# A change to a kernel

A Trainium2 kernel in raw Bass. Each change is traced through the code before it is run; then its result is given, and at the end why.

## The inputs

The reference program's inputs, by name, type and shape:

~~~text
x: float32 [16, 128, 256]
ctx_512: float32 [16, 128, 128]
itok_BxS2xS_0_7: int32 [16, 128, 128]
L0_attn_W_Q: float32 [16, 256, 64]
L0_attn_b_Q: float32 [16, 64]
L0_attn_W_K: float32 [16, 256, 64]
L0_attn_b_K: float32 [16, 64]
L0_attn_W_V: float32 [16, 256, 64]
L0_attn_b_V: float32 [16, 64]
L0_attn_W_O: float32 [16, 64, 256]
L0_attn_b_O: float32 [256]
L0_xattn_proj_in: float32 [8, 512, 256]
L0_xattn_proj_out: float32 [8, 256, 512]
L0_ffn_router_w: float32 [256, 16]
L0_ffn_wg_r: float32 [16, 256, 64]
L0_ffn_wu_r: float32 [16, 256, 64]
L0_ffn_wd_r: float32 [16, 64, 256]
L0_ffn_wg_s: float32 [2, 256, 128]
L0_ffn_wu_s: float32 [2, 256, 128]
L0_ffn_wd_s: float32 [2, 128, 256]
L1_attn_Wqkv: float32 [256, 768]
L1_attn_Wproj: float32 [256, 256]
L1_attn_bproj: float32 [256]
L1_xattn_Wq: float32 [256, 256]
L1_xattn_bq: float32 [256]
L1_xattn_Wk: float32 [128, 256]
L1_xattn_bk: float32 [256]
L1_xattn_Wv: float32 [128, 256]
L1_xattn_bv: float32 [256]
L1_xattn_Wo: float32 [256, 256]
L1_xattn_bo: float32 [256]
L1_ffn_gate_w: float32 [8, 256]
L1_ffn_gate_b: float32 [8]
L1_ffn_rms_w: float32 [8]
L1_ffn_w1: float32 [8, 256, 512]
L1_ffn_b1: float32 [8, 512]
L1_ffn_w2: float32 [8, 512, 256]
L1_ffn_b2: float32 [8, 256]
~~~

## The kernel

This version passes the check below. Parts that the changes do not touch are left out, as marked.

~~~python
import math
import concourse.bass as bass
from concourse import mybir
DT = mybir.dt
F32, F32R, BF16, I32 = DT.float32, DT.float32r, DT.bfloat16, DT.int32
ACT = mybir.ActivationFunctionType
ALU = mybir.AluOpType
AX = mybir.AxisListType
P = 128
B, S, D = 16, 128, 256
DC = D // P
GB = 4
NG = B // GB
GT = GB * S
H = 16
QH = 4
NQ = GB * H // QH
E_OUT, E_HID = 8, 512
HC = E_HID // P
R_N, R_MID, SH_HID = 16, 64, 256
# ... lines 21 to 25 left out
HD = 16
# ... lines 27 to 29 left out
class Region:
    def __init__(self, nc, start, size):
        self.nc, self.start, self.at, self.end = nc, start, start, start + size
    def place(self, name, shape, dt):
        size = 1
        for n in shape[1:]:
            size *= n
        size = (size * (2 if dt == BF16 else 4) + 31) // 32 * 32
        t = self.nc.alloc_sbuf_tensor_at(name, shape, dt, offset=self.at)
        self.at += size
        assert self.at <= self.end, (name, self.at - self.start)
        return t
    def again(self):
        return Region(self.nc, self.start, self.end - self.start)
class Stage:
    pass
def router_products(nc, out, xh, xl, w, n):
    both = [w[:, i, :, :].rearrange("p t n -> p (t n)") for i in range(DC)]
    nc.tensor.matmul(out, xh[0], both[0], start=True, stop=False)
    for i in range(DC):
        nc.tensor.matmul(out[:, 0:n], xl[i], w[:, i, 0, :], start=False, stop=False)
    return nc.tensor.matmul(out, xh[1], both[1], start=False, stop=True)
# ... lines 52 to 57 left out
def program(nc, x_in, ctxT_in, itokT_in, w_a1, w_e1i, w_e1o, w_ffn, w_a4, w_a5, w_e6i, w_e6o,
# ... lines 59 to 63 left out
    KB = 1024
    keep = Region(nc, base, 34 * KB)
    r3 = Region(nc, keep.end, 16 * KB)
    r1 = Region(nc, r3.end, 64 * KB)
    r2 = Region(nc, r1.end, nc.sbuf_usable_end - r1.end - 64)
# ... lines 69 to 76 left out
    gates = keep.place("gates", [P, B, E_OUT], F32)
    bq5 = keep.place("bq5", [P, DC], F32)
    rw = keep.place("rw", [P, DC, 2, R_N], F32R)
    gw = keep.place("gw", [P, DC, 2, E_OUT], F32R)
# ... lines 81 to 93 left out
    ps = nc.alloc_psum_tensor("ps", [P, 8, GT], F32)
    def pair(region, name, shape):
        return region.place(name + "_h", shape, F32R), region.place(name + "_l", shape, F32R)
    wA1 = pair(r1, "wA1", [P, 8 * RAW])
    r1b = r1.again()
    FU = (2 * DC + 2) * FC * P // 8
    wF = pair(r1b, "wF", [P, 8 * FU])
    r1c = r1.again()
    n_Qs = r1c.place("nQs", [P, PAIRS, GB, S], F32R)
    a5_at = r1c.at
    wA5 = pair(r1c, "wA5", [P, 1536])
    slots6 = [pair(r1c, f"w6_{i}", [P, 2 * RAW]) for i in range(2)]
    n_XB = r1c.place("nXB", [P, GB, D], F32)
    n_at = r2.end // 32 * 32 - 32 * KB - 2 * GB * H * ZW * 4
    n_end = Region(nc, n_at, r2.end - n_at)
# ... lines 109 to 111 left out
    wA4 = pair(r3, "wA4", [P, 2048])
# ... lines 113 to 118 left out
    b2rows = r3b.place("b2rows", [P, E_OUT, D], F32)
    b2sum = r3b.place("b2sum", [P, D], F32)
    ebase = r3b.place("ebase", [P, GB, E_OUT], F32)
    lgT = r3b.place("lgT", [P, 2, GT], F32)
# ... lines 123 to 154 left out
    wo4 = Region(nc, r3.start + (2048 + 1536) * 4, 2 * KB).place("wo4", [P, DC * D], F32)
    wo5 = Region(nc, a5_at + (1536 + 1024) * 4, 2 * KB).place("wo5", [P, DC * D], F32)
# ... lines 157 to 160 left out
    GW, WT, NGW, NP = 2, 2 * S, B // 2, 2 * B
    W = Stage()
# ... lines 163 to 170 left out
    W.XT = [pair(m, "wXT0", [P, DC, WT]), None]
    W.V[0] = m.place("wV0", [P, GW, H, 64], F32)
    m2_hidden_at = w_slot(1)
    m.at += 8 * KB
# ... lines 175 to 177 left out
    W.zT = pair(m, "wzT", [P, 8, S])
# ... lines 179 to 183 left out
    W.XT[1] = pair(m, "wXT1", [P, DC, WT])
    a1_raw = raw + [Region(nc, m2_hidden_at + 4 * i * KB, 4 * KB).place(f"a1raw{i + 2}", [P, RAW], F32) for i in range(6)]
    a1_loaded = raw_loaded + [sem(f"a1_loaded{i + 2}") for i in range(6)]
    W.s = signals("w", "g_full xt_hi g_evac bq_ready s_full s_max p_exp rec_done p_ready pt_full pt_ready z_full zt_hi zt_ready "
# ... lines 188 to 193 left out
    def w_of_step(p):
# ... lines 195 to 197 left out
        own, later = [("v", (G, j)) for j in range(4)], G + 1 < NGW
        q, key = ([(kind, (G + 1, j)) for j in range(4)] if later else [] for kind in "qk")
        if not later:
            return ([own[0:1], own[1:2], [], own[2:3]], [own[3:4], [], [], []], [[], [], [], []], [[], [], [], []])[k]
        return ([own[0:1], own[1:2], [("x", (G + 1, 0))], own[2:3]],
                [q[0:1], q[1:2], [], q[2:3]],
                [q[3:4], key[0:1], [], key[1:2]],
                [key[2:3], key[3:4], [], own[3:4]])[k]
# ... lines 206 to 219 left out
    def w_sync(sp):
        s = W.s
        for j in range(NG):
            if j >= 2:
                sp.wait_ge(s["gates_done"], (j - 1) * GB * E_OUT)
            load_ctx(sp, j, ctxg1[:, j % 2, :, :].rearrange("p b s -> p (b s)"), W.ctx_loaded[j % 2])
            sp.dma_start(itokg[:, j % 2, :, :].rearrange("p b s -> p (b s)"),
                         itokT_in[:, j * GT:(j + 1) * GT]).then_inc(W.ctx_loaded[j % 2], 16)
    def load_ctx(sp, g, to, done):
        sp.dma_start(to, ctxT_in[:, bass.ds(g * GT, GT)]).then_inc(done, 16)
    def w_pool(pool):
        s = W.s
        for p in range(NP + 6):
# ... lines 233 to 239 left out
            if 0 <= p - 1 < NP:
                pool.wait_ge(s["rec_done"], p)
                for half in range(2):
                    own = W.Pr[:, (p - 1) % 3, half, :, :]
                    scale = W.rec[:, (p - 1) % 3, half * QH:(half + 1) * QH]
                    nc.gpsimd.tensor_tensor(own, own, scale.unsqueeze(2).broadcast_to([P, QH, S]), ALU.mult).then_inc(s["p_ready"], 1)
# ... lines 246 to 249 left out
    def w_tensor(pe, after):
# ... lines 251 to 263 left out
        def project(G, kind, j):
            w, unit = (w_q, 0) if kind == "q" else (w_k, 2)
            xh, xl = W.XT[G % 2]
# ... lines 267 to 277 left out
        def project_v(G, j):
            b, half = divmod(j, 2)
            xh, xl = W.XT[G % 2]
# ... lines 281 to 373 left out
    def w_scalar(act, after):
        s = W.s
        def x_hi(G):
            F = w_fill(G, "x")
            act.wait_ge(s["g_full"], F + 1)
            nc.scalar.activation(W.XT[G % 2][0][:, :, :].rearrange("p a b -> p (a b)"), ps[:, WG0 + F % 2, :],
                                 ACT.Identity).then_inc(s["xt_hi"], 1)
# ... lines 381 to 388 left out
        def transposed_p(n):
            act.wait_ge(s["pt_full"], n + 1)
            nc.scalar.activation(W.PT[:, n % 2, :, :].rearrange("p a b -> p (a b)"), ps[:, WTB[n % 2], :],
                                 ACT.Identity).then_inc(s["pt_ready"], 1)
        def z_hi(p):
            act.wait_ge(s["z_full"], p + 1)
            nc.scalar.activation(W.zT[0][:, p % 2 * 4:p % 2 * 4 + 4, :].rearrange("p a b -> p (a b)"), ps[:, WZB, :],
                                 ACT.Identity).then_inc(s["zt_hi"], 1)
        x_hi(0)
        for k in A1_BY_ACT:
            act.wait_ge(a1_loaded[k], 16)
            nc.scalar.activation(wA1[0][:, k * RAW:(k + 1) * RAW], a1_raw[k][:, :], ACT.Identity).then_inc(split_act, 1)
# ... lines 401 to 420 left out
    def w_vector(v, link, split_first, extra, c2, after):
        s = W.s
        def fill(kind, i):
# ... lines 424 to 426 left out
            if kind == "x":
                v.wait_ge(s["xt_hi"], G + 1)
                xh, xl = (x[:, :, :].rearrange("p a b -> p (a b)") for x in W.XT[G % 2])
                last = nc.vector.tensor_tensor(xl, bank, xh.bitcast(F32), ALU.subtract)
            else:
# ... lines 432 to 440 left out
                else:
# ... lines 442 to 444 left out
                    last = nc.vector.tensor_tensor(W.V[G % 2][:, b, half * 8:(half + 1) * 8, :],
                                                   bank.rearrange("p (h e) -> p h e", h=8),
                                                   bv1[:, half * GT:(half + 1) * GT].rearrange("p (h e) -> p h e", h=8), ALU.add)
# ... lines 448 to 455 left out
        def z_lo(p):
            v.wait_ge(s["zt_hi"], p + 1)
            own = slice(p % 2 * 4, p % 2 * 4 + 4)
            nc.vector.tensor_tensor(W.zT[1][:, own, :].rearrange("p a b -> p (a b)"), ps[:, WZB, :],
                                    W.zT[0][:, own, :].rearrange("p a b -> p (a b)").bitcast(F32), ALU.subtract).then_inc(s["zt_ready"], 1)
        def gates_of(p, part):
# ... lines 462 to 465 left out
            for e in range(4 * u + 2 * part, 4 * u + 2 * part + 2):
                nc.vector.scalar_tensor_tensor(junk[:, :], itokg[:, j % 2, b % GB, :], float(e), ctxg1[:, j % 2, b % GB, :],
                                               ALU.is_equal, ALU.mult, accum_out=gates[:, b, e:e + 1]).then_inc(s["gates_done"], 1)
                v.wait_ge(s["gates_done"], b * E_OUT + e + 1)
# ... lines 470 to 518 left out
            for kind, i in w_following(p):
                if kind == "w":
                    split_unit(v, c2.first, i, cut(c2.slot0, i * RAW, RAW), RAW)
                elif kind == "x":
                    mix_transposed_x(v, c2, i)
                else:
                    after["u"](0, i)
        for b in range(B):
            if 2 * b + 5 >= NP + 5:
                norm_a(b)
                norm_b(b)
        v.wait_ge(s["x_done"], B)
    NU = 2 * NG * HC
    NG_STEPS = 13
    def mix_setup(tag, gelu, win, wout, first, pair0, per):
        c = Stage()
# ... lines 535 to 545 stand in the diff
            c.t1 = r3b.place(tag + "t1", [P, B], F32)
            c.t2 = r3b.place(tag + "t2", [P, B], F32)
            c.b1 = r3b.place(tag + "b1", [P, 2, HC], F32)
        else:
            c.slots = [pair(m, f"{tag}w{i}", [P, 2 * RAW]) for i in range(2)]
            c.slot0 = [Region(nc, r1.start + at * KB, 8 * KB).place(f"{tag}w{at}", [P, 2 * RAW], F32R) for at in (8, 40)]
        c.end, c.n = m.at, [0]
        c.s = signals(tag, "g_full xt_hi g_evac u_full hi_ready lo_ready d_full comb_done ln_var rstd_ready x_done "
                           "logits lt_taken lg_back lg_taken ex_ready step b1_ready b2_step half_full")
        return c
    M2 = mix_setup("m2", False, w_e1i, w_e1o, U_E0, U_PAIR, 6)
    M6 = mix_setup("m6", True, w_e6i, w_e6o, U_E6, U_PAIR6, 4)
    def load_unit(sp, base, k, src, ncols):
        sp.wait_ge(prep_done, base + (k - 1))
        sp.dma_start(raw[k % 2][:, 0:ncols], src).then_inc(raw_loaded[k % 2], 16)
    def split_unit(v, base, k, w, ncols, on=nc.vector, quarter=None, whole=None):
# ... lines 562 to 568 left out
        if whole is not None:
# ... lines 570 to 583 left out
    def mix_sync(sp, c):
        with sp.Fori(0, E_OUT // 2) as i:
            base = i * c.per + c.pair0
            odd, even = i * 2 + 1, (i * 2 + 2) % E_OUT
            load_unit(sp, base, 0, c.win[bass.ds(odd, 1)].rearrange("a p n -> (a p) n"), RAW)
            load_unit(sp, base, 1, c.wout[bass.ds(odd, 1)].rearrange("a p n -> (a p) n"), RAW)
            if not c.gelu:
# ... lines 591 to 595 left out
    def mix_order(c):
        start = [] if c.gelu else [("d", 0), ("d", 1)]
        beside = {7: [("b", 1), ("g", (1, 0))], 9: [("g", (1, 1))], 13: [("g", (2, 2))], 17: [("g", (3, 2))]} if c.gelu else {}
        for u in range(M_EARLY, NU):
# ... lines 600 to 602 left out
            if c.gelu and u == 6:
                start.append(("l", NG - 1))
            start.append(("d", u - 2))
            if u == 5:
                start += [("x", 6), ("x", 7)]
            start += beside.get(u, [])
            if u % HC == 2 and u >= HC + 2 and (c.gelu or u != HC + 2):
                start.append(("c", u // HC - 1))
            elif u == 2 * HC and not c.gelu:
                start.append(("c", 0))
        return start
    def mix_x_bank(c, k):
        return 5 if c.gelu and k < M_EARLY_X else 4 + k % 2
    def mix_tensor_parts(pe, c):
        def transposed_x(k):
            g, ch = divmod(k, DC)
            if ch == 0:
                pe.wait_ge(*((N.s["x_done"], (NG + g + 1) * GB) if c.gelu else (W.s["x_done"], (g + 1) * GB)))
            if k < 2 and not c.gelu:
                pe.wait_ge(W.s["g_evac"], w_fill(NGW - 1, "v", 2 + k) + 1)
            if c.gelu and k == 0:
                pe.wait_ge(N.s["g_evac"], n_filled(NGG - 1, NF - 1))
                pe.wait_ge(N.s["z_ready"], NSEQS - GB)
            if c.gelu and k == 4:
                pe.wait_ge(c.s["lg_taken"], 1)
            elif c.gelu and k == 7:
                pe.wait_ge(c.s["lt_taken"], NG - 1)
            pe.wait_ge(c.s["g_evac"], k + (2 if c.gelu and k < M_EARLY_X else 1))
            for j in range(GB):
# ... lines 632 to 646 stand in the diff
                last = nc.tensor.transpose(ps[:, 5, j * 2 * E_OUT:(j + 1) * 2 * E_OUT],
                                           lgT[0:2 * E_OUT, j // GB, j % GB * S:(j % GB + 1) * S], ident[0:2 * E_OUT, 0:2 * E_OUT])
            last.then_inc(c.s["lg_back"], 1)
        def up(i, u):
            e2, r = divmod(u, NG * HC)
            g, ch = divmod(r, HC)
            first = type(i) is int
            if first and ch == 0 and e2 == 0:
                pe.wait_ge(c.s["g_evac"], (g + 1) * DC + 2)
            if first and u < 2 and not c.gelu:
                pe.wait_ge(W.s["p_exp"], 2 * NP - 1 + u)
            if first and u == 0:
                pe.wait_ge(prep_done, c.first + 1)
            elif r == 0:
                pe.wait_ge(prep_done, i * c.per + (c.pair0 + 2 * e2))
            slot = c.slot0 if first and e2 == 0 else c.slots[e2]
            wh, wl = (t[:, 0:RAW].rearrange("p (k n) -> p k n", k=DC) for t in slot)
# ... lines 664 to 670 stand in the diff
            q, ch = divmod(u, HC)
            if type(i) is int and u == 0:
                pe.wait_ge(prep_done, c.pair0)
            pe.wait_ge(c.s["lo_ready"], i * NU + u + 3)
            if ch == 0:
                pe.wait_ge(c.s["comb_done"], i * (2 * B) + GB * (q + 1))
            slot = c.slot0 if type(i) is int and e2 == 0 else c.slots[e2]
            wh, wl = (t[:, RAW:2 * RAW].rearrange("p (k n) -> p k n", k=HC) for t in slot)
            for j in range(GB):
                acc = ps[:, (2, 6)[q % 2] + j // 2, (j % 2) * D:(j % 2 + 1) * D]
                last = split3(nc, acc, c.hT[0][:, ch, j * S:(j + 1) * S], c.hT[1][:, ch, j * S:(j + 1) * S],
                              wh[:, ch, :], wl[:, ch, :], ch == 0 and j % 2 == 0, ch == HC - 1 and j % 2 == 1,
                              skip_group_check=True)
                if halves and j % 2 == 1:
                    last.then_inc(c.s["half_full"], 1)
            if ch == HC - 1 and not halves:
                last.then_inc(c.s["d_full"], 1)
        return {"x": transposed_x, "l": logits, "b": logits_back, "u": up, "d": down}
    def mix_tensor(pe, c, parts, between=None):
        for kind, k in mix_order(c):
            if kind in "xlb":
                parts[kind](k)
            elif kind in "ud":
                parts[kind](0, k)
        up, down = parts["u"], parts["d"]
        with pe.Fori(1, E_OUT // 2) as i:
            for u in range(NU):
# ... lines 698 to 706 stand in the diff
            e2, ch = u // (NG * HC), u % HC
            if c.gelu and u == 0:
                act.wait_ge(c.s["b1_ready"], i + 1)
            act.wait_ge(c.s["u_full"], i * NU + u + 1)
            if c.gelu:
                bias = c.b1[:, e2, ch:ch + 1]
                nc.scalar.activation(c.h32[:, u % 2, :], ps[:, u % 2, :], ACT.Gelu, bias=bias)
                nc.scalar.activation(c.hT[0][:, ch, :], ps[:, u % 2, :], ACT.Gelu, bias=bias).then_inc(c.s["hi_ready"], 1)
            else:
                nc.scalar.activation(c.hT[0][:, ch, :], ps[:, u % 2, :], ACT.Relu).then_inc(c.s["hi_ready"], 1)
# ... lines 717 to 723 stand in the diff
        for kind, k in mix_order(c):
            if kind == "x":
                parts["x"](k)
            elif kind == "u":
                hidden(0, k)
        with act.Fori(1, E_OUT // 2) as i:
            for u in range(NU):
                hidden(i, u)
    def mix_pool(pool, c):
        if c.gelu:
            gate_root(pool, c, 1)
            pool.wait_ge(c.s["b2_step"], 4)
            pool.wait_ge(c.s["step"], NG_STEPS + 8)
            for g in range(2, NG):
                own = slice(g * GB, (g + 1) * GB)
                nc.gpsimd.tensor_tensor(c.ex[:, own, :], ebase[:, :, :], c.lg[:, own, :], ALU.pow).then_inc(c.s["ex_ready"], 1)
        groups = [slice(g * GB, (g + 1) * GB) for g in range(NG)]
        if c.gelu:
            groups[NG - 1:] = [slice(B - GB, B - 2), slice(B - 2, B)]
        for g, own in enumerate(groups):
            pool.wait_ge(c.s["ln_var"], g + 1)
            nc.gpsimd.tensor_tensor(rstd[:, own], veps[:, own], mhalf[:, own], ALU.pow).then_inc(c.s["rstd_ready"], 1)
    def gate_root(pool, c, half):
        own = slice(half * 8, half * 8 + 8)
        pool.wait_ge(c.s["step"], half * NG_STEPS + 4)
        nc.gpsimd.tensor_tensor(c.t2[:, own], c.t1[:, own], mhalf[:, own], ALU.pow).then_inc(c.s["rstd_ready"], 1)
# ... lines 750 to 757 left out
    def copy_logits(v, c, g):
        v.wait_ge(c.s["logits"], g + 1)
        nc.vector.tensor_copy(lgT[0:2 * E_OUT, g % 2, :], ps[0:2 * E_OUT, 5, :]).then_inc(c.s["lt_taken"], 1)
    def take_logits(v, c, half):
        v.wait_ge(c.s["lg_back"], half + 1)
        nc.vector.reduce_sum(c.ex[:, half * 8:half * 8 + 8, :],
                             ps[:, 5, 0:2 * GB * 2 * E_OUT].rearrange("p (b t e) -> p b e t", b=2 * GB, t=2), AX.X).then_inc(c.s["lg_taken"], 1)
    def gate_scale(v, c, at, part):
# ... lines 766 to 770 left out
        own = slice(at * GB, (at + 1) * GB) if part == 2 and at >= 2 else slice(at * 8, at * 8 + 8)
        lg, ex, t1, t2 = c.lg[:, own, :], c.ex[:, own, :], c.t1[:, own], c.t2[:, own]
        n_own = own.stop - own.start
        def over(t):
            return t.unsqueeze(2).broadcast_to([P, n_own, E_OUT])
        def across(row):
            return row.unsqueeze(1).broadcast_to([P, n_own, row.shape[1]])
        if part == 0:
# ... lines 779 to 783 left out
            step(nc.vector.tensor_scalar(t1, t1, 1.0 / E_OUT, 2.0 ** -23, ALU.mult, ALU.add))
        elif part == 1:
            v.wait_ge(c.s["rstd_ready"], half + 1)
            step(nc.vector.tensor_tensor(lg, lg, over(t2), ALU.mult))
            step(nc.vector.tensor_tensor(lg, lg, across(row_rms), ALU.mult))
            step(nc.vector.reduce_max(t1, lg, AX.X))
            step(nc.vector.tensor_tensor(lg, lg, over(t1), ALU.subtract))
            assert c.n[0] == half * NG_STEPS + 8
        else:
            v.wait_ge(c.s["ex_ready"], at if at >= 2 else 1)
            step(nc.vector.reduce_sum(t1, ex, AX.X))
            step(nc.vector.reciprocal(t2, t1))
            step(nc.vector.tensor_scalar(t1, t2, 1e-6, None, ALU.add))
            step(nc.vector.reciprocal(t1, t1))
            step(nc.vector.tensor_tensor(ng[:, own], t1, t2, ALU.mult))
    def mix_vector_start(v, c):
        v.sem_inc(c.s["g_evac"], 2)
        v.sem_inc(c.s["lo_ready"], 2)
        v.sem_inc(c.s["comb_done"], (1 if c.gelu else 2) * GB)
# ... lines 803 to 809 stand in the diff
            nc.vector.tensor_scalar(c.b1[:, :, :].rearrange("p a b -> p (a b)"), col_b1[:, bass.ds(i * (2 * HC), 2 * HC)],
                                    1.0, None, ALU.mult).then_inc(c.s["b1_ready"], 1)
    def mix_vector_parts(v, c):
        def hidden(i, u):
            ch = u % HC
            v.wait_ge(c.s["hi_ready"], i * NU + u + 1)
            if c.gelu:
                last = nc.vector.tensor_tensor(c.hT[1][:, ch, :], c.h32[:, u % 2, :], c.hT[0][:, ch, :].bitcast(F32), ALU.subtract)
            else:
                last = nc.vector.scalar_tensor_tensor(c.hT[1][:, ch, :], ps[:, u % 2, :], 0.0,
                                                      c.hT[0][:, ch, :].bitcast(F32), ALU.max, ALU.subtract)
            last.then_inc(c.s["lo_ready"], 1)
        def weights(i, u):
            base = i * c.per + c.pair0
            if u in (3, 5):
                k = (u - 3) // 2
                split_unit(v, base, k, cut(c.slots[1], k * RAW, RAW), RAW)
            if u in (8, 12) and not c.gelu:
# ... lines 828 to 833 left out
    def mix_vector(v, c, parts, beside=None, between=None):
# ... lines 835 to 843 left out
        def combine(i, q):
            e2, g = divmod(q, NG)
            if c.gelu and type(i) is int and i == 0 and e2 == 1:
                add_biases(g)
            v.wait_ge(c.s["d_full"], i * (2 * NG) + q + 1)
            for j in range(GB):
                t = g * GB + j
                gate = ng[:, t:t + 1] if c.gelu else gates[:, t, bass.ds(i * 2 + e2, 1)]
                acc = ps[:, (2, 6)[q % 2] + j // 2, (j % 2) * D:(j % 2 + 1) * D]
                nc.vector.scalar_tensor_tensor(X[:, t, :], acc, gate, X[:, t, :], ALU.mult, ALU.add).then_inc(c.s["comb_done"], 1)
        def stats_of(g):
            seqs = range(g * GB, (g + 1) * GB)
            v.wait_ge(c.s["comb_done"], (E_OUT - 1) * B + (g + 1) * GB + 2 * GB)
            for t in seqs:
                n[0] += 1
                nc.vector.bn_stats(stats[:, t, :], X[:, t, :]).then_inc(c.s["step"], 1)
            v.wait_ge(c.s["step"], n[0])
            for t in seqs:
                n[0] += 1
                nc.vector.bn_aggr(mv[:, t, :], stats[:, t, :]).then_inc(c.s["step"], 1)
            v.wait_ge(c.s["step"], n[0])
            own = slice(g * GB, (g + 1) * GB)
            nc.vector.tensor_scalar(veps[:, own].unsqueeze(2), mv[:, own, 1:2], LN_EPS, None, ALU.add).then_inc(c.s["ln_var"], 1)
        def normalise(g):
            v.wait_ge(c.s["rstd_ready"], g + (3 if c.gelu else 1))
            for t in range(g * GB, (g + 1) * GB):
                nc.vector.tensor_scalar(X[:, t, :], X[:, t, :], mv[:, t, 0:1], rstd[:, t:t + 1],
                                        ALU.subtract, ALU.mult).then_inc(c.s["x_done"], 1)
        for kind, k in mix_order(c):
# ... lines 873 to 883 left out
            elif kind == "c":
                combine(0, k)
        if c.gelu:
# ... lines 887 to 889 left out
        with v.Fori(1, E_OUT // 2 - 1) as i:
            mix_biases(c, i)
            for u in range(NU):
                hidden(i, u)
                if u % HC == 2:
                    combine(i, u // HC - 1)
                weights(i, u)
        i = E_OUT // 2 - 1
        mix_biases(c, i)
        for u in range(NU):
            hidden(i, u)
            q = u // HC - 1
            if u % HC == 2:
                combine(i, q)
                if q >= NG:
                    stats_of(q - NG)
# ... lines 906 to 920 stand in the diff
            v.wait_ge(c.s["half_full"], h + 1)
            for j, t in enumerate(of_half(h)):
                nc.vector.scalar_tensor_tensor(X[:, t, :], ps[:, 6 + h, j * D:(j + 1) * D], ng[:, t:t + 1], X[:, t, :],
                                               ALU.mult, ALU.add).then_inc(c.s["comb_done"], 1)
        def stats_half(h):
            v.wait_ge(c.s["comb_done"], E_OUT * B - GB + 2 * (h + 1) + 2 * GB)
            for t in of_half(h):
                n[0] += 1
                nc.vector.bn_stats(stats[:, t, :], X[:, t, :]).then_inc(c.s["step"], 1)
            v.wait_ge(c.s["step"], n[0])
            for t in of_half(h):
                n[0] += 1
                nc.vector.bn_aggr(mv[:, t, :], stats[:, t, :]).then_inc(c.s["step"], 1)
            v.wait_ge(c.s["step"], n[0])
            own = slice(of_half(h).start, of_half(h).stop)
            nc.vector.tensor_scalar(veps[:, own].unsqueeze(2), mv[:, own, 1:2], LN_EPS, None, ALU.add).then_inc(c.s["ln_var"], 1)
# ... lines 937 to 950 left out
    F3.XT = pair(m, "f3XT", [P, DC, GT])
    F3.gs = m.place("f3gs", [P, 2, GT], F32)
    F3.tt = m.place("f3tt", [P, 2, GT], F32)
    F3.h32 = m.place("f3h32", [P, 2, GT], F32)
    F3.combT = m.place("f3combT", [P, GT], F32R)
# ... lines 956 to 962 left out
    F3.hT = pair(m, "f3hT", [P, 3, GT])
    F3.r = m.place("f3r", [P, GB, D], F32)
    m2 = Region(nc, M2.end, r2.end - M2.end)
    F3.sel32 = m2.place("f3sel32", [P, FC - SC, P], F32)
    F3.sel = r1b.place("f3sel", [P, FC - SC, P], F32R)
    F3.s = signals("f3", "xs_loaded xt_hi g_full g_evac soft_exp comb_ready gu_full sg_ready t_done hi_ready h_ready "
# ... lines 969 to 1010 left out
    def ffn_last(g):
        return type(g) is int and g == NG - 1
# ... lines 1013 to 1016 left out
    def ffn_sync(sp):
        s = F3.s
        with sp.Fori(1, NG) as g:
            sp.wait_ge(s["xt_hi"], g * DC + C1)
# ... lines 1021 to 1038 left out
    def ffn_tensor_x(pe):
# ... lines 1040 to 1043 left out
        def transposed_x(g, ch):
            src = X if type(g) is int and g in (-1, NG - 1) else F3.Xs
            if src is F3.Xs:
# ... lines 1047 to 1056 left out
    def ffn_tensor(pe, first_keys, first_queries):
# ... lines 1058 to 1061 left out
        def up(g, c):
            pe.wait_ge(s["sg_ready"], g * FC + c + 1)
            pe.wait_ge(s["t_done"], g * FC + c + 1)
            for part in range(2):
                at = (part * FC + c) * P
                for k in range(DC):
                    last = split3(nc, ps[:, 2 * part + c % 2, :], wgu[0][:, k, at:at + P], wgu[1][:, k, at:at + P],
                                  F3.XT[0][:, k, :], F3.XT[1][:, k, :], k == 0, k == DC - 1)
# ... lines 1070 to 1077 left out
        def down(g, c):
            pe.wait_ge(s["h_ready"], g * FC + c + 1 + C1)
            if c == 0:
                pe.wait_ge(s["r_done"], g * GB + C1)
            for j in range(GB):
                acc = ps[:, 6 + j // 2, (j % 2) * D:(j % 2 + 1) * D]
                last = split3(nc, acc, F3.hT[0][:, c % 3, j * S:(j + 1) * S], F3.hT[1][:, c % 3, j * S:(j + 1) * S],
                              wd[0][:, c, :], wd[1][:, c, :], c == 0 and j % 2 == 0, c == FC - 1 and j % 2 == 1,
                              skip_group_check=True)
            if c == FC - 1:
                last.then_inc(s["d_full"], 1)
        def logits(g):
            bank = g_fill(g, FL)
            pe.wait_ge(s["g_evac"], ffn_evac(g, -1))
            for j in range(GB):
                xh, xl = ([x[:, i, j * S:(j + 1) * S] for i in range(DC)] for x in F3.XT)
# ... lines 1094 to 1101 left out
        def steps(g, order):
            for kind, c in order:
                if kind == "x":
                    transposed_x(g, c)
                elif kind == "l":
                    logits(g)
# ... lines 1108 to 1113 left out
                elif kind == "d":
                    down(g, c)
# ... lines 1116 to 1121 left out
    def ffn_scalar(act):
        s = F3.s
        act.sem_inc(s["sg_ready"], 2)
        act.sem_inc(s["xt_hi"], C1)
        def transposed_x(g, ch):
            act.wait_ge(s["g_full"], ffn_full(g, ffn_x(g, ch)))
            to = N.XT0 if ffn_last(g) else F3.XT
            nc.scalar.activation(to[0][:, ch, :], ps[:, 4 + ch % 2, :], ACT.Identity).then_inc(s["xt_hi"], 1)
        def steps(g, order):
            for kind, c in order:
# ... lines 1132 to 1139 left out
                elif kind == "h":
# ... lines 1141 to 1144 left out
                    nc.scalar.activation(F3.hT[0][:, c % 3, :], F3.h32[:, c % 2, :], ACT.Identity).then_inc(s["hi_ready"], 1)
                elif kind in ("nk evac", "nq evac"):
                    n_hi_qk(act, 0, kind[1], c)
        for ch in range(DC):
# ... lines 1149 to 1153 left out
    def ffn_transposed_x(v, g, ch):
        s = F3.s
        v.wait_ge(s["xt_hi"], (g + 1) * DC + ch + 1 + C1)
        to = N.XT0 if ffn_last(g) else F3.XT
# ... lines 1158 to 1161 left out
        v.sem_inc(s["g_evac"], 2)
# ... lines 1163 to 1172 left out
    def ffn_vector(v, link, of_mixture, following):
# ... lines 1174 to 1176 left out
        def logits(g):
# ... lines 1178 to 1181 left out
            nc.vector.tensor_tensor(F3.lg[:, :, :], F3.comb[:, :, :], over(F3.t1[:, :], R_N), ALU.subtract).then_inc(s["g_evac"], 1)
# ... lines 1183 to 1207 left out
                nc.vector.tensor_tensor(F3.h32[:, c % 2, :], F3.tt[:, c % 2, :], ps[:, 4 + c % 2, :], ALU.mult).then_inc(s["g_evac"], 1)
# ... lines 1209 to 1214 left out
            nc.vector.tensor_tensor(lo, src, hi.bitcast(F32), ALU.subtract).then_inc(s["g_evac"], 1)
# ... lines 1216 to 1235 left out
        def norm(g):
            v.wait_ge(s["rstd_ready"], g + 1)
            for j in range(GB):
                nc.vector.tensor_scalar(X[:, g * GB + j, :], sums_of(g)[:, j, :], mv[:, j, 0:1], rstd[:, j:j + 1],
                                        ALU.subtract, ALU.mult).then_inc(s["x_done"], 1)
            v.wait_ge(s["x_done"], (g + 1) * GB)
        def steps(g, order):
            if type(g) is not int:
                link.begin(g, 1, F_LINKS)
            for kind, c in order:
                if kind == "x":
                    ffn_transposed_x(v, g, c)
                    if ffn_last(g) and c == DC - 1:
                        following()
                elif kind in ("nk evac", "nq evac"):
# ... lines 1251 to 1266 stand in the diff
                        n, at = (768, k * 768) if k < 2 else (256, 1536 + (k - 2) * 256)
                        split_unit(v, U_A4, k, cut(wA4, at, n), n, quarter=(D, k + 1) if k < 2 else None, whole=None if k < 2 else wo4[:, (k - 2) * D:(k - 1) * D])
                elif kind == "c":
                    gates_transposed(g)
                elif kind == "h":
                    v.wait_ge(s["hi_ready"], g * FC + c + 1)
                    nc.vector.tensor_tensor(F3.hT[1][:, c % 3, :], F3.h32[:, c % 2, :], F3.hT[0][:, c % 3, :].bitcast(F32),
                                            ALU.subtract).then_inc(s["h_ready"], 1)
                elif kind == "m":
                    norm_stats(g - 1)
                elif kind == "n":
                    norm(g - 1)
            if type(g) is not int:
                link.end(NG - 1)
        ffn_groups(v, steps)
# ... lines 1282 to 1289 left out
    NGG = 2 * NG
    NQUADS, NSEQS = NGG * NQ, NGG * GB
# ... lines 1292 to 1294 left out
    N = Stage()
    m = r2.again()
    nQc_h = m.place("nQc_h", [P, DC, GT], F32R)
    N.XT = F3.XT
    m.at += 2 * DC * GT * 4
    N.Qc = nQc_h, m.place("nQc_l", [P, DC, GT], F32R)
    N.Kc = pair(m, "nKc", [P, DC, GT])
    N.CT = pair(m, "nCT", [P, GT])
    N.ctxg = m.place("nctxg", [P, GT], F32)
    m.at = r2.start + 32 * KB
    N.r = m.place("nr", [P, 2, D], F32)
    N.z = m.place("nz", [P, 2, D], F32)
    N.zT = m.place("nzT", [P, 2, DC, S], F32)
    N.rec = m.place("nrec", [P, H], F32)
    N.zr = m.place("nzr", [P, 4, S], F32)
    N.PT = m.place("nPT", [P, 2, QH, S], F32)
    N.XT0 = pair(Region(nc, m.at, 8 * KB), "nXT0", [P, DC, GT])
    N.Kc0 = pair(Region(nc, keep.start + B * D * 4, 8 * KB), "nKc0", [P, DC, GT])
    f_last = Region(nc, r1.start + 8 * FU * 4, 4 * KB).place("f3last", [P, GB, D], F32)
    N.Pr = m.place("nPr", [P, 4, QH, S], F32)
    assert m.at <= n_at
    N.V, N.Km, N.Qs, N.XB = n_V, n_Km, n_Qs, n_XB
    N.s = signals("n", "g_full g_evac xt_hi qk_hi ct_hi ct_ready ctx_loaded s_full s_max p_ready pt_full pt_even pt_odd z_full "
                       "z_zeroed zr_ready zb_full rec_done z_ready zt_full zt_ready eps_added o_full r_done xb_ready ln_var rstd_ready x_done")
    N.q_laid = [sem(f"n_q_laid{j}") for j in range(2)]
    N.k_laid = [sem(f"n_k_laid{j}") for j in range(2)]
# ... lines 1321 to 1338 left out
    def n_seq(kind, n, lag):
        return [(kind, (n - lag) // 4)] if (n - lag) % 4 == 0 and 0 <= (n - lag) // 4 < NSEQS else []
    N_STEPS = NQUADS + 17
    def n_order():
        order = list(n_fills(0).values())
        for n in range(N_STEPS):
            order += n_quad("s", n) + n_seq("zt", n, 9) + n_quad("t", n, 2) + n_quad("pv", n, 3)
            order += n_seq("zb", n, 7) + n_seq("o", n, 10) + n_fill_of(n) + n_following(n)
        return order
    def n_order_scalar():
        order = list(n_fills(0).values())
        for n in range(N_STEPS):
            order += n_quad("t", n, 2) + n_quad("s", n)
            order += ([("me", 0)] if n == NQUADS - NQ + M_E_AT else []) + (n_following(n, 1) if n >= NQUADS else [])
            order += n_seq("ze", n, 5) + n_seq("zt", n, 8) + n_fill_of(n) + (n_following(n, 1) if n < NQUADS else [])
        return order
    def n_order_vector():
        order = list(n_fills(0).values())
        for n in range(N_STEPS):
            later = n_following(n - 1, 1)
            shared = [f for f in later if f[0] in ("mx", "ml")]
            order += n_quad("s", n) + shared + n_seq("zn", n, 8) + n_quad("t", n, 2)
            order += n_seq("nb", n, 16) + n_seq("ns", n, 14) + n_seq("na", n, 11)
            order += n_fill_of(n - 1) + [f for f in later if f not in shared] + ([("fs", 0)] if n == 2 else []) + ([("fn", 0)] if n == 4 else [])
        return order
    def n_order_pool():
        order = []
        for n in range(N_STEPS):
# ... lines 1367 to 1374 stand in the diff
        return order + ([("mu", M_U_AT.index(k - later))] if k - later in M_U_AT else [])
    n_ring = [f for f in n_order() if f[0] in ("x", "k", "q", "v") or f[0] == "zb" and f[1] < NSEQS - GB]
    n_place = {f: F for F, f in enumerate(n_ring)}
    def n_bank(f):
        return ps[:, G0 + (n_place[f] % 2 if f in n_place else 0), :]
    def n_taken(f):
        kind, i = f
        if kind == "zb":
            return N.s["z_ready"], i + 1
        return N.s["g_evac"], n_filled(i[0], {"x": 0, "k": NK, "q": NQF, "v": NV}[kind] + i[1])
    def n_x(G):
        return N.XT0 if G == 0 else N.XT
    def n_keys(G):
        return N.Kc0 if G == 0 else N.Kc
    def n_sync(sp, beside):
        s = N.s
        def lay(to, j, own, c, x, done):
            seqs, tok = slice(2 * j, 2 * j + 2), slice(2 * j * S, (2 * j + 2) * S)
            sp.dma_start(to[own, :, seqs, :].rearrange("e p b s -> e p (b s)").bitcast(F32),
                         c[:, x, tok].bitcast(F32)).then_inc(done[j], 16)
        def lay_keys(G, j, *only):
            for x in only or range(2):
                for t in range(3):
                    own = slice(HD * (3 * x + t), HD * (3 * x + t + 1))
                    lay(N.Km[:, :, x, :, :], j, own, n_keys(G)[t // 2], x, N.k_laid)
        def lay_queries(j, *only):
            for x in only or range(2):
                for t in range(3):
                    own = slice(HD * (3 * x + t), HD * (3 * x + t + 1))
                    lay(N.Qs[:, :, :, :], j, own, N.Qc[t % 2], x, N.q_laid)
# ... lines 1405 to 1433 left out
    def n_pool(pool, beside):
# ... lines 1435 to 1457 left out
        for kind, i in n_order_pool():
# ... lines 1459 to 1465 left out
            elif kind == "na" and i % GB == GB - 1 and i + 1 < NSEQS:
# ... lines 1467 to 1475 left out
    def n_projections(pe):
        s = N.s
        def g_fill(*f):
            F = n_place[f]
            if F >= 2:
                pe.wait_ge(*n_taken(n_ring[F - 2]))
# ... lines 1482 to 1503 left out
    def n_tensor(pe, after, projections):
# ... lines 1505 to 1525 left out
        def scores(n):
# ... lines 1527 to 1535 left out
            if c.mask is not None:
                nc.tensor.matmul(bank, identb[:, :], c.mask[:, :, :].rearrange("p a b -> p (a b)"), start=True, stop=False)
            for i in range(2):
                p = 2 * q + i
                last = nc.tensor.matmul(bank[:, i * 2 * S:(i + 1) * 2 * S], N.Qs[0:ROWS, p, b, :],
                                        N.Km[0:ROWS, p, :, b, :],
                                        start=c.mask is None, stop=c.mask is None or i == 1)
# ... lines 1543 to 1565 left out
        def back_z(B):
            pe.wait_ge(s["zr_ready"], B + 1)
            if ("zb", B) in n_place:
                bank = g_fill("zb", B)
            else:
                pe.wait_ge(s["g_evac"], n_filled(NGG - 1, NF - 1))
                pe.wait_ge(s["z_ready"], B)
                bank = n_bank(("zb", B))
# ... lines 1574 to 1576 left out
        def transpose_z(B):
            pe.wait_ge(s["z_ready"], B + 1)
# ... lines 1579 to 1592 left out
        for kind, i in n_order():
# ... lines 1594 to 1613 left out
            elif kind == "zb":
# ... lines 1615 to 1629 left out
    def n_hi(act, kind, i, out, signal, **bias):
        act.wait_ge(N.s["g_full"], n_filled(i[0], {"x": 0, "k": NK, "q": NQF}[kind] + i[1]))
        nc.scalar.activation(out, n_bank((kind, i)), ACT.Identity, **bias).then_inc(signal, 1)
    def n_hi_qk(act, G, kind, ch):
# ... lines 1634 to 1639 left out
        bias = {} if b_col is None else {"bias": b_col[:, ch:ch + 1]}
        to = (n_keys(G) if kind == "k" else N.Qc)[0]
        n_hi(act, kind, (G, ch), to[:, ch, :], N.s["qk_hi"], **bias)
    def n_scalar(act, after):
        s = N.s
        def transposed_p(n):
            act.wait_ge(s["pt_full"], n + 1)
            nc.scalar.activation(N.PT[:, n % 2, :, :].rearrange("p a b -> p (a b)"), ps[:, TB[n % 2], :],
                                 ACT.Identity).then_inc(s["pt_odd"], 1)
        for kind, i in n_order_scalar():
            if kind == "me":
                act.wait_ge(M6.s["step"], 8)
                nc.scalar.activation(M6.ex[:, 0:8, :], M6.lg[:, 0:8, :], ACT.Exp, scale=2.0).then_inc(M6.s["ex_ready"], 1)
            elif kind == "x":
                if i[0] > 0:
                    n_hi(act, kind, i, N.XT[0][:, i[1], :], s["xt_hi"])
            elif kind in ("k", "q"):
                if i[0] > 0:
                    n_hi_qk(act, i[0], kind, i[1])
            elif kind == "t":
                if i % 2:
                    transposed_p(i)
            elif kind == "s":
                act.wait_ge(s["s_max"], i + 1)
                for j in range(QH):
                    last = nc.scalar.activation(N.Pr[:, i % 4, j, :], ps[:, SB[i % 2], j * S:(j + 1) * S], ACT.Exp,
# ... lines 1666 to 1672 stand in the diff
                        act.wait_ge(N.q_laid[j], NGG * LAID)
                        act.sem_inc(waited_act, 1)
                after["x"](i)
            elif kind == "mu":
                after["u"](0, i)
            elif kind == "ze":
                act.wait_ge(s["z_full"], i + 1)
                if i > 0:
                    act.wait_ge(s["zb_full"], i)
                nc.scalar.activation(N.zr[:, :, :].rearrange("p a b -> p (a b)"), ps[:, ZB5, :],
                                     ACT.Identity).then_inc(s["zr_ready"], 1)
            elif kind == "zt":
                act.wait_ge(s["zt_full"], i + 1)
                nc.scalar.activation(N.zT[:, i % 2, :, :].rearrange("p a b -> p (a b)"), ps[:, EB, 0:D],
                                     ACT.Identity).then_inc(s["zt_ready"], 1)
    def n_lo_x(v, G, ch):
        s = N.s
        v.wait_ge(s["xt_hi"], G * DC + ch + 1)
        nc.vector.tensor_tensor(N.XT[1][:, ch, :], n_bank(("x", (G, ch))), N.XT[0][:, ch, :].bitcast(F32),
                                ALU.subtract).then_inc(s["g_evac"], 1)
    def n_lo_qk(v, G, kind, ch):
# ... lines 1694 to 1699 left out
        if b_col is None:
# ... lines 1701 to 1705 left out
    def n_vector(v, link, of_ffn, c6, after):
        s = N.s
        def value(G, b):
# ... lines 1709 to 1712 left out
            if c.bv is None:
# ... lines 1714 to 1717 left out
        def normalised(B):
            zz = n_bank(("zb", B)).rearrange("p (h e) -> p h e", h=H)
# ... lines 1720 to 1722 left out
            nc.vector.tensor_tensor(N.z[:, B % 2, :].rearrange("p (h e) -> p h e", h=H), zz[:, :, 0:HD],
                                    N.rec[:, :].unsqueeze(2).broadcast_to([P, H, HD]), ALU.mult).then_inc(s["z_ready"], 1)
# ... lines 1725 to 1802 left out
    with block as block:
        @block.sync
        def _(sp):
            def load_x(g):
                own = slice(g * GB, (g + 1) * GB)
                sp.dma_start(X[:, own, :], x_in[own].rearrange("b s d -> s b d")).then_inc(x_loaded[g], 16)
# ... lines 1809 to 1850 left out
            for own in [slice(g * GB, (g + 1) * GB) for g in range(NG - 1)] + [slice(B - GB, B - 2), slice(B - 2, B)]:
                sp.wait_ge(M6.s["x_done"], own.stop)
                sp.dma_start(out[own].rearrange("b s d -> s b d"), X[:, own, :]).then_inc(out_stored, 16)
# ... lines 1854 to 1910 left out
        def _(v):
            link = Link(v)
            def constants():
                nc.vector.tensor_scalar(bq5[:, :], col_bq5, 1 / 4.0, None, ALU.mult).then_inc(consts_dve, 1)
                both = ((rw, col_rw[:, 0:DC * R_N].rearrange("p (k n) -> p k n", k=DC)),
                        (gw, col_rw[:, DC * R_N:].rearrange("p (k n) -> p k n", k=DC)))
                for w, col in both:
                    nc.vector.tensor_copy(w[:, :, 0, :], col).then_inc(consts_dve, 1)
                v.wait_ge(consts_dve, 5)
                for w, col in both:
# ... lines 1921 to 1953 left out
            of_mixture = mix_vector(v, M2, m2, lambda: (ffn_selector(v), ffn_vector_start(v)), lambda ch: ffn_vector_begin(v, ch))
            def start_n():
                v.wait_ge(F3.s["g_evac"], ffn_evac(NG - 1, ffn_x(NG - 1, DC - 1)))
                for name in ("g_full", "xt_hi", "g_evac"):
                    v.sem_inc(N.s[name], DC)
            of_ffn = ffn_vector(v, link, of_mixture, start_n)
# ... lines 1960 to 1966 left out
def kernel(**inputs):
# ... lines 1968 to 1992 left out
    down = [a[f"L0_ffn_wd_{n}"].reshape(-1, 256) for n in "sr"]
    x["w_ffn"] = np.concatenate([chunked(np.concatenate(gu, 1)), chunked(np.concatenate(down, 0))], 1)
# ... lines 1995 to 2018 left out
~~~

## The check

Each version is built for the chip and then run in the instruction-level simulator with its race detector on. The run must end, and the outputs must be finite and agree with the reference within bounds. A version can fail by a data race, a semaphore race, a deadlock, NaN or inf, wrong values, a read of memory that it has not written, or a refusal by the build. The simulator fills memory that was never written with NaN and refuses most reads of bytes that still belong to an earlier tile.

## Change 1, to the kernel above

~~~diff
--- before.py
+++ after.py
@@ -535,11 +535,14 @@
         c.gelu, c.win, c.wout = gelu, win, wout
         c.first, c.pair0, c.per = first, pair0, per
         m = r2.again()
-        c.XT = pair(m, tag + "XT", [P, NG, DC, GT])
+        own = pair(m, tag + "XT", [P, NG, DC, GT])
+        c.XT = [[x[:, g, :, :] for g in range(NG)] for x in own]
         m.at = n_km_at if gelu else m2_hidden_at
         c.hT = pair(m, tag + "hT", [P, HC, GT])
         if gelu:
             c.slots, c.slot0 = slots6, slots6[0]
+            for x, x0 in zip(c.XT, pair(Region(nc, a5_at, 8 * KB), tag + "XT0", [P, DC, GT])):
+                x[0] = x0[:, :, :]
             c.h32 = m.place(tag + "h32", [P, 2, GT], F32)
             c.lg = r3b.place(tag + "lg", [P, B, E_OUT], F32)
             c.ex = r3b.place(tag + "ex", [P, B, E_OUT], F32)
@@ -632,15 +635,15 @@
                 last = nc.tensor.transpose(ps[:, mix_x_bank(c, k), j * S:(j + 1) * S], X[:, g * GB + j, ch * P:(ch + 1) * P], ident[:, :])
             last.then_inc(c.s["g_full"], 1)
         def logits(g):
-            pe.wait_ge(c.s["g_evac"], max(g + 1, 2) * DC + 2)
+            pe.wait_ge(c.s["g_evac"], (g + 1) * DC + 2)
             if g == 1:
                 pe.wait_ge(c.s["lt_taken"], 1)
             both = [gw[:, i, :, :].rearrange("p t e -> p (t e)") for i in range(DC)]
             rows_hl, rows_h = ps[0:2 * E_OUT, 5, :], ps[0:E_OUT, 5, :]
-            nc.tensor.matmul(rows_hl, both[0], c.XT[0][:, g, 0, :], start=True, stop=False)
+            nc.tensor.matmul(rows_hl, both[0], c.XT[0][g][:, 0, :], start=True, stop=False)
             for i in range(DC):
-                nc.tensor.matmul(rows_h, gw[:, i, 0, :], c.XT[1][:, g, i, :], start=False, stop=False)
-            nc.tensor.matmul(rows_hl, both[1], c.XT[0][:, g, 1, :], start=False, stop=True).then_inc(c.s["logits"], 1)
+                nc.tensor.matmul(rows_h, gw[:, i, 0, :], c.XT[1][g][:, i, :], start=False, stop=False)
+            nc.tensor.matmul(rows_hl, both[1], c.XT[0][g][:, 1, :], start=False, stop=True).then_inc(c.s["logits"], 1)
         def logits_back(half):
             pe.wait_ge(c.s["lt_taken"], 2 * half + 2)
             for j in range(2 * GB):
@@ -664,7 +667,7 @@
             pe.wait_ge(c.s["lo_ready"], i * NU + u + 1)
             for k in range(DC):
                 last = split3(nc, ps[:, u % 2, :], wh[:, k, ch * P:(ch + 1) * P], wl[:, k, ch * P:(ch + 1) * P],
-                              c.XT[0][:, g, k, :], c.XT[1][:, g, k, :], k == 0, k == DC - 1)
+                              c.XT[0][g][:, k, :], c.XT[1][g][:, k, :], k == 0, k == DC - 1)
             last.then_inc(c.s["u_full"], 1)
         def down(i, u, halves=False):
             e2 = u // (NG * HC) % 2
@@ -698,9 +701,9 @@
                 up(i, u)
                 down(i, u - 2)
         i = E_OUT // 2
-        down(i, -2)
         if between:
             between()
+        down(i, -2)
         down(i, -1, halves=c.gelu)
     def mix_scalar_parts(act, c):
         def hidden(i, u):
@@ -717,7 +720,7 @@
         def transposed_x(k):
             g, ch = divmod(k, DC)
             act.wait_ge(c.s["g_full"], k + 1)
-            nc.scalar.activation(c.XT[0][:, g, ch, :], ps[:, mix_x_bank(c, k), :], ACT.Identity).then_inc(c.s["xt_hi"], 1)
+            nc.scalar.activation(c.XT[0][g][:, ch, :], ps[:, mix_x_bank(c, k), :], ACT.Identity).then_inc(c.s["xt_hi"], 1)
         return {"x": transposed_x, "u": hidden}
     def mix_scalar(act, c, parts):
         hidden = parts["u"]
@@ -803,7 +806,7 @@
     def mix_transposed_x(v, c, k):
         g, ch = divmod(k, DC)
         v.wait_ge(c.s["xt_hi"], k + 1)
-        nc.vector.tensor_tensor(c.XT[1][:, g, ch, :], ps[:, mix_x_bank(c, k), :], c.XT[0][:, g, ch, :].bitcast(F32),
+        nc.vector.tensor_tensor(c.XT[1][g][:, ch, :], ps[:, mix_x_bank(c, k), :], c.XT[0][g][:, ch, :].bitcast(F32),
                                 ALU.subtract).then_inc(c.s["g_evac"], 1)
     def mix_biases(c, i):
         if c.gelu:
@@ -906,15 +909,18 @@
             if u % HC == 3 and q >= NG:
                 if between and u == NU - 1:
                     between(0)
-                normalise(q - NG)
+                    between(1)
+                else:
+                    normalise(q - NG)
             weights(i, u)
         if not c.gelu:
-            between(1)
-            combine(i, 2 * NG - 1)
+            def last_combine():
+                normalise(NG - 2)
+                combine(E_OUT // 2 - 1, 2 * NG - 1)
             def last_norm():
                 normalise(NG - 1)
                 v.wait_ge(c.s["x_done"], B)
-            return lambda: stats_of(NG - 1), last_norm
+            return last_combine, lambda: stats_of(NG - 1), last_norm
         def of_half(h):
             return range(B - GB + 2 * h, B - GB + 2 * h + 2)
         def combine_half(h):
@@ -1251,16 +1257,18 @@
                     n_lo_qk(v, 0, kind[1], c)
                 elif kind == "l":
                     logits(g)
+                    if type(g) is int and g == 0:
+                        of_mixture[0]()
                 elif kind == "a":
                     residual(g - 1)
                 elif kind == "r":
                     router(g)
                     if type(g) is int and g == 0:
-                        of_mixture[0]()
+                        of_mixture[1]()
                 elif kind == "t":
                     product(g, c)
                     if type(g) is int and g == 0 and c == 1:
-                        of_mixture[1]()
+                        of_mixture[2]()
                         v.sem_inc(stage_done, 1)
                     if type(g) is int and g == 0 and 4 <= c < 8:
                         k = c - 4
@@ -1367,8 +1375,8 @@
             order += n_quad("s", n) + n_seq("na", n, 11) + n_seq("ns", n, 14)
             order += [("mg", 0)] if n == NQUADS - NQ + M_G_AT[0] + 1 else []
         return order
-    M_X_AT, M_L_AT, M_U_AT, M_D_AT = (6, 7, 8, 9, 14, 15), (10, 11, 16), (16, 17, 18, 19), (20, 21)
-    M_B_AT, M_G_AT, M_E_AT = (12,), (12, 13, 17), 16
+    M_X_AT, M_L_AT, M_U_AT, M_D_AT = (2, 4, 7, 9, 15, 16), (6, 11, 17), (16, 17, 18, 19), (20, 21)
+    M_B_AT, M_G_AT, M_E_AT = (13,), (13, 14, 17), 17
     def n_following(n, later=0):
         k = n - (NQUADS - NQ)
         order = [("m" + kind, at.index(k)) for kind, at in (("b", M_B_AT), ("x", M_X_AT), ("l", M_L_AT), ("d", M_D_AT), ("g", M_G_AT)) if k in at]
@@ -1666,7 +1674,7 @@
                                                 bias=negm[:, i % 4, j:j + 1])
                 last.then_inc(s["p_ready"], 1)
             elif kind == "mx":
-                if i == 0:
+                if i == DC:
                     for j in range(2):
                         act.wait_ge(N.k_laid[j], NGG * LAID)
                         act.sem_inc(waited_act, 1)
~~~

### Trace

1. The diff, in its order.
- `mix_setup`: `c.XT` becomes two lists of per-group views. With `gelu`, group 0 moves to a new pair `m6XT0` at `a5_at`, 8 KiB.
- `logits`: the `g_evac` threshold drops from `max(g + 1, 2) * DC + 2` to `(g + 1) * DC + 2`; operands are reindexed.
- `up`, ACT `transposed_x`, `mix_transposed_x`: reindexing only.
- `mix_tensor`: `between()` moves ahead of `down(i, -2)`.
- `mix_vector` tail: `between(1)` comes earlier; `normalise(NG - 2)` and `combine(.., 2 * NG - 1)` go into `last_combine`; three closures are returned.
- `ffn_vector`: calls closures 0, 1, 2 at `l`, `r`, `t`.
- `M_X_AT`, `M_L_AT`, `M_B_AT`, `M_G_AT`, `M_E_AT`: new positions in the last 16 quads of N.
- `n_scalar`: the `k_laid`/`q_laid` waits move from `mx` 0 to `mx` `DC`.

2. Shapes and space. `own[0]` is [P, 4, 2, 512], so `x[:, g, :, :]` is [P, 2, 512], matching `x0[:, :, :]`. `c.XT[0][g][:, k, :]` is [P, 512], as before. Each XT0 tensor is 2*512*4 = 4096 bytes, so the pair fills the 8 KiB Region exactly and the assert holds.

3. Does XT0 overwrite something live? `wA5` is two tensors of 1536*4 = 6144 bytes, covering `a5_at` to +12288; `slots6` begins there. XT0 covers +0 to +8192. `wo5` starts at (1536+1024)*4 = 10240, beyond it. The overlap is with `wA5_h` and the first 2 KiB of `wA5_l`. The printed guard is `pe.wait_ge(N.s["g_evac"], n_filled(NGG - 1, NF - 1))` at k == 0, which puts the last projection's evacuation before the transpose, and ACT's write follows `g_full`. The output projection's read is in left-out lines; what is printed suggests `wo5`. Nothing wrong is shown here.

4. The moved `laid` waits. Groups 1 to 3 stay in r2, where N's `Kc` and `Qc` also live, and `lay` DMAs read those. Group 0's new bytes are not read by those DMAs. `mx` 2 (`DC`) is the first group-1 write by ACT, and the waits precede it on ACT's queue. The DVE low-half write of k = 2 waits on `xt_hi` >= 3, so it follows as well.

5. The logits threshold. `mix_vector_start` adds 2 to `g_evac`; k = 0 and 1 add two more, giving 4. `logits(0)` needs (0+1)*2+2 = 4, so it has its own inputs. `logits(1)` needs 6 = 2+4, also correct.

6. The schedule. `NQ = GB * H // QH` = 4*16/4 = 16; `NGG` = 8; `NQUADS` = 128; `NSEQS` = 32; `NQUADS - NQ` = 112. `n_following(n)` uses k = n - 112. The old first `mx` was k = 6, n = 118; the new one is k = 2, n = 114. Are PE's waits for `mx` 0 satisfiable there? They are printed in full:
- `x_done` >= (NG + 0 + 1)*GB = 20. Sequence 19's normalisation has lag 16, so `nb` falls at n = 4*19+16 = 92, well before.
- `g_evac` of the last group's fills; their exact steps are left out.
- `pe.wait_ge(N.s["z_ready"], NSEQS - GB)`, a wait for 28.

7. Who brings `z_ready` to 28? `normalised(B)` adds 1 per sequence; `n_taken` confirms the count with `N.s["z_ready"], i + 1`, as does `transpose_z` with `B + 1`. No advance increment is printed; `start_n` raises only `g_full`, `xt_hi` and `g_evac`. So 28 requires `normalised(27)`, which reads `n_bank(("zb", 27))`, the product of PE's `back_z(27)`.

8. Where is `back_z(27)` on PE? In `n_order`, `n_seq("zb", n, 7)` yields B = (n-7)/4. B = 26 is at n = 111; B = 27 at n = 115. Within one n the list ends with `n_following(n)`. PE therefore meets, in order: zb 26 (n = 111), mx 0 (n = 114), zb 27 (n = 115).

At n = 114 PE can see `z_ready` at most 27, from B = 0..26. The wait for 28 blocks PE's own queue, and the instruction that would permit B = 27 stands behind it. The PE reorder the Trainium skill's TensorE page allows concerns only LDWEIGHTS pulled ahead; matmuls keep program order, so zb 27 cannot pass. DVE then stops at `zn` 27, whose lag of 8 puts it at n = 116. Nothing else raises the count. In the passing code mx 0 at n = 118 came after zb 27 at 115, which is why the constant 28 held. This is a circular wait on every schedule.

9. Could another path bypass that wait? `c.gelu and k == 0` is exactly M6's index 0, and `at.index(2)` = 0 in `M_X_AT`. The PE dispatch of `mx` is in left-out lines, but `mix_tensor_parts` returns `transposed_x` as `"x"` and the diff does not touch its waits.

10. Bank 5 in the new order. `ml` 0 is now at k = 6, before mx 2 at k = 7. `logits(0)` writes `ps[0:16, 5, :]`, and `copy_logits` on DVE reads it, signalling `lt_taken`. `transposed_x(2)` on PE waits only `g_evac` >= 4 (if k is early) or 3, counts already met before `logits(0)`; the `lt_taken`/`lg_taken` waits exist for k == 4 and k == 7 only. If 2 < `M_EARLY_X` (value left out, though the k == 4 `lg_taken` wait suggests it), the transpose overwrites bank 5 while DVE may be reading it. That is a second fault, a possible race, at n = 119 and hence behind the block of step 8.

11. The M2 tail. `between(0)`, `between(1)` are issued at u = NU - 1 after `hidden`, while PE calls `between()` before the remaining `down`s. `combine(.., 7)` waits `d_full`, which PE raises in `down(i, -1)` after `between()`. DVE's call now comes at `l` of group 0. `stats_of(3)` still follows it, and `normalise(2)` precedes `normalise(3)`. The order of the unseen FFN pieces cannot be checked; no fault is shown in the printed lines.

12. Weighing. The circular wait at mx 0 is certain on every schedule and met first; the bank 5 race lies later and depends on an unprinted constant. The forecast is a deadlock: PE waits for `z_ready` 28 at n = 114 with zb 27 queued behind it at n = 115.

Verdict before the run: it deadlocks (chance of passing: 5 in 100).

### Result

The version deadlocked.

~~~text
DeadlockException: Deadlock detected!
simulate(): machine quiescent with 31 timeline(s) still parked — deadlock:
  core 0 I-1025: parked on SemWait { wait: SyncWait { sync_type: semaphore, id: 237, ant_name: Some("n_ln_var"), wait_mode: sem_ge_imm, wait_value: Some(27), wait_reg: None }, receive_overhead_ns: 35 }
  core 0 I-12481: parked on SemWait { wait: SyncWait { sync_type: semaphore, id: 174, ant_name: Some("m6_g_full"), wait_mode: sem_ge_imm, wait_value: Some(1), wait_reg: None }, receive_overhead_ns: 8 }
[cut]
~~~

## Trying a fix

Step 8 found it: ACT is parked on m6_g_full >= 1, which mx 0 never raises; the rest is cut. Since zn 27 falls at n = 116, behind scores(116), mx 0 needs position 4 or later. Step 10's bank 5 slip needs an lt_taken wait at mx 2.

~~~diff
--- before.py
+++ after.py
@@ -627,4 +627,6 @@
                 pe.wait_ge(N.s["g_evac"], n_filled(NGG - 1, NF - 1))
                 pe.wait_ge(N.s["z_ready"], NSEQS - GB)
+            if c.gelu and k == 2:
+                pe.wait_ge(c.s["lt_taken"], 1)
             if c.gelu and k == 4:
                 pe.wait_ge(c.s["lg_taken"], 1)
@@ -1376,5 +1378,5 @@
             order += [("mg", 0)] if n == NQUADS - NQ + M_G_AT[0] + 1 else []
         return order
-    M_X_AT, M_L_AT, M_U_AT, M_D_AT = (2, 4, 7, 9, 15, 16), (6, 11, 17), (16, 17, 18, 19), (20, 21)
+    M_X_AT, M_L_AT, M_U_AT, M_D_AT = (4, 5, 7, 9, 15, 16), (6, 11, 17), (16, 17, 18, 19), (20, 21)
     M_B_AT, M_G_AT, M_E_AT = (13,), (13, 14, 17), 17
     def n_following(n, later=0):
~~~

At n = 116 PE has issued zb 27 and scores(116), so DVE can reach zn 27 and raise z_ready to 28. Mx 1 at n = 117 and ml 0 at n = 118 each find the preceding evacuation reachable. The lt_taken wait at n = 119 is met by the logits copy that DVE likely makes at 119. The remaining risk is the g_evac wait, since the last fills are left out, and the unprinted order around the M2 tail. Chance of passing: 73 in 100.

The patched version passed the check.

The run confirms that the patched version passes; it was not run on a chip. The patch cures the cycle. It gives up part of the early start: `mx` 0 moves from position 2 to 4, `mx` 1 from 4 to 5. "needs position 4 or later" holds only while the wait for 28 stays. No run tested the `lt_taken` hunk alone; its need at k == 2 rests on the left-out `M_EARLY_X`, its timing on left-out DVE dispatch.

## Why change 1 failed

The rule comes from the code: a queue must not wait for an increment that depends on its own later instruction.

In the kernel before the change `mx` 0 stood at k = 6, n = 118, after `zb` 27, which kept the wait for 28 safe. A chip would hang too; the Trainium skill's hang page lists unsatisfiable semaphore waits as a cause.

The trace in hindsight. The forecast was right. Steps 6 to 8 decided it.

One clause of step 8 is inexact: "DVE then stops at `zn` 27". `n_order_vector` puts the shared `mx` 0 at n = 115, ahead of `zn` 27 at n = 116. It waits `c.s["xt_hi"]` >= 1, which ACT cannot give, so DVE stops there at the latest.

Step 1 puts every new position in the last 16 quads of N, but positions 16 and 17 are n = 128 and 129, after the last quad. Step 6's list leaves out PE's wait on `c.s["g_evac"]`, which at k == 0 needs at most the 2 that `mix_vector_start` adds. Step 10's "waits only" is also inexact: at k == 2 `ch` is 0, so PE waits for `x_done` >= 24 as well, which does not order bank 5. Step 10's race was not run and rests on the unprinted `M_EARLY_X`. The patched version adds a `lt_taken` >= 1 wait at k == 2, so it does not have that fault. Step 3 on the output projection and step 11 on the FFN pieces rested on left-out lines. The deadlock does not settle them, but the patched version keeps both edits and passed the check.

To carry over. When instructions move earlier in a queue's order, recompute each wait that moves with them: find every step of the same queue that the needed increments depend on, also through the order of the other queues, and check that all of them still come first. `zb` 27 alone is not enough here: at position 3 `mx` 0 would follow it on PE, but DVE would meet its own `mx` 0 at n = 116 ahead of `zn` 27, and the wait would still be circular.
